# Attention head pipeline: PSUM banks reassigned (two transpose banks, one bank shared by the V and output projections), per-engine order rebuilt, three heads peeled before the loop

A Trainium2 kernel in raw Bass, reviewed for correctness before it was run.

## The reference

~~~python
import numpy as np
import jax
import jax.numpy as jnp
def _softmax(x, axis=-1):
    return jax.nn.softmax(x, axis=axis)
def _gelu(x):
    return jax.nn.gelu(x, approximate=True)
def _silu(x):
    return jax.nn.silu(x)
def _sigmoid(x):
    return jax.nn.sigmoid(x)
def _layernorm(x, axis=-1, eps=1e-05):
    m = jnp.mean(x, axis=axis, keepdims=True)
    v = jnp.var(x, axis=axis, keepdims=True)
    return (x - m) / jnp.sqrt(v + eps)
def _scatter_add(tgt, idx, src, axis=0):
    return tgt.at[idx].add(src)
def _segment_sum(src, seg, n):
    return jax.ops.segment_sum(src, seg, n)
kernel_name = 'mk_adaln_d1_jaxref_r8_d61b3a'
def setup_inputs(seed: int=0):
    np.random.seed(seed)
    _w = jnp.asarray
    def _L0_attn_setup():
        import jax, jax.numpy as jnp
        import numpy as np
        INFTY_APPROX = 1e+30
        ROTARY_BASE = 10000.0
        ATTN_SCALE = 1.0 / 128.0
        def rope(x):
            T, D = (x.shape[-2], x.shape[-1])
            half = D // 2
            pos = jnp.arange(T, dtype=jnp.float32)[:, None]
            freqs = jnp.power(ROTARY_BASE, -jnp.arange(half, dtype=jnp.float32) / half)[None, :]
            rad = pos * freqs
            cos = jnp.cos(rad).astype(x.dtype)
            sin = jnp.sin(rad).astype(x.dtype)
            even, odd = jnp.split(x, 2, axis=-1)
            r_even = even * cos - odd * sin
            r_odd = even * sin + odd * cos
            return jnp.concatenate([r_even, r_odd], axis=-1)
        key = jax.random.key(seed)
        ks = jax.random.split(key, 5)
        B, T, M, H, D = (2, 256, 256, 16, 128)
        stddev = M ** (-0.5)
        return {'x': jax.random.normal(ks[0], (B, T, M), dtype=jnp.float32), 'wq': stddev * jax.random.normal(ks[1], (M, H, D), dtype=jnp.float32), 'wk': stddev * jax.random.normal(ks[2], (M, H, D), dtype=jnp.float32), 'wv': stddev * jax.random.normal(ks[3], (M, H, D), dtype=jnp.float32), 'wo': stddev * jax.random.normal(ks[4], (H, D, M), dtype=jnp.float32)}
    _L0_attn_in = _L0_attn_setup()
    def _L0_ffn_setup():
        import jax, jax.numpy as jnp
        import numpy as np
        B, S, H, E, K, I = (2, 128, 256, 32, 8, 96)
        key = jax.random.key(seed)
        ks = jax.random.split(key, 5)
        scaled = lambda k, shp, fan: jax.random.normal(k, shp, jnp.float32) * fan ** (-0.5)
        return {'hidden_states': jax.random.normal(ks[0], (B, S, H), jnp.float32), 'router_w': scaled(ks[1], (E, H), H), 'w_gate': scaled(ks[2], (E, H, I), H), 'w_up': scaled(ks[3], (E, H, I), H), 'w_down': scaled(ks[4], (E, I, H), I)}
    _L0_ffn_in = _L0_ffn_setup()
    _L0_c = _w((lambda *s: np.random.randn(*s).astype(np.float32) * 0.05)(4, 256))
    _L0_wmod = _w((lambda *s: np.random.randn(*s).astype(np.float32) * 0.05)(256, 6 * 256) * 256 ** (-0.5))
    _d = {'L0_attn_x': _L0_attn_in['x'], 'L0_attn_wq': _L0_attn_in['wq'], 'L0_attn_wk': _L0_attn_in['wk'], 'L0_attn_wv': _L0_attn_in['wv'], 'L0_attn_wo': _L0_attn_in['wo'], 'L0_ffn_router_w': _L0_ffn_in['router_w'], 'L0_ffn_w_gate': _L0_ffn_in['w_gate'], 'L0_ffn_w_up': _L0_ffn_in['w_up'], 'L0_ffn_w_down': _L0_ffn_in['w_down'], 'L0_c': _L0_c, 'L0_wmod': _L0_wmod}
    _x0 = _d['L0_attn_x']
    _d['L0_attn_x'] = jax.random.normal(jax.random.fold_in(jax.random.key(seed), 1), (4, 512, 256), dtype=_x0.dtype)
    del _x0
    return _d
def reference(L0_attn_x, L0_attn_wq, L0_attn_wk, L0_attn_wv, L0_attn_wo, L0_ffn_router_w, L0_ffn_w_gate, L0_ffn_w_up, L0_ffn_w_down, L0_c, L0_wmod):
    def _L0_attn_ref(x, wq, wk, wv, wo):
        import jax, jax.numpy as jnp
        import numpy as np
        INFTY_APPROX = 1e+30
        ROTARY_BASE = 10000.0
        ATTN_SCALE = 1.0 / 128.0
        def rope(x):
            T, D = (x.shape[-2], x.shape[-1])
            half = D // 2
            pos = jnp.arange(T, dtype=jnp.float32)[:, None]
            freqs = jnp.power(ROTARY_BASE, -jnp.arange(half, dtype=jnp.float32) / half)[None, :]
            rad = pos * freqs
            cos = jnp.cos(rad).astype(x.dtype)
            sin = jnp.sin(rad).astype(x.dtype)
            even, odd = jnp.split(x, 2, axis=-1)
            r_even = even * cos - odd * sin
            r_odd = even * sin + odd * cos
            return jnp.concatenate([r_even, r_odd], axis=-1)
        T = x.shape[1]
        q = jnp.einsum('bim,mhd->bhid', x, wq)
        k = jnp.einsum('bim,mhd->bhid', x, wk)
        v = jnp.einsum('bim,mhd->bhid', x, wv)
        q = rope(q)
        k = rope(k)
        mult = jnp.asarray(ATTN_SCALE ** 0.5, dtype=x.dtype)
        s = jnp.einsum('bhid,bhjd->bhij', q * mult, k * mult)
        i = jnp.arange(T)[:, None]
        j = jnp.arange(T)[None, :]
        mask = jnp.less(i, j).astype(s.dtype)[None, None, :, :]
        s = s - jnp.asarray(INFTY_APPROX, dtype=s.dtype) * mask
        p = jax.nn.softmax(s, axis=-1)
        o = jnp.einsum('bhij,bhjd->bhid', p, v)
        r = jnp.einsum('bhid,hdm->bim', o, wo)
        return r
    def _L0_ffn_ref(hidden_states, router_w, w_gate, w_up, w_down):
        import jax, jax.numpy as jnp
        import numpy as np
        B, S, H, E, K, I = (2, 128, 256, 32, 8, 96)
        Bq, Sq, Hd = hidden_states.shape
        x = hidden_states.reshape(-1, Hd)
        logits = x @ router_w.T
        probs = jax.nn.softmax(logits.astype(jnp.float32), axis=-1)
        rw, sel = jax.lax.top_k(probs, K)
        rw = rw / jnp.sum(rw, axis=-1, keepdims=True)
        rw = rw.astype(x.dtype)
        def body(acc, operand):
            e, wg, wu, wd = operand
            w_e = jnp.sum(jnp.where(sel == e, rw, jnp.zeros_like(rw)), axis=-1)
            h = jax.nn.silu(x @ wg) * (x @ wu)
            return (acc + h @ wd * w_e[:, None], None)
        acc0 = jnp.zeros_like(x)
        acc, _ = jax.lax.scan(body, acc0, (jnp.arange(E), w_gate, w_up, w_down))
        return acc.reshape(Bq, Sq, Hd)
    x = L0_attn_x
    mod = (_silu(L0_c) @ L0_wmod).reshape(L0_c.shape[0], 6, 1, -1)
    sa, ca, ga, sb, cb, gb = (mod[:, 0], mod[:, 1], mod[:, 2], mod[:, 3], mod[:, 4], mod[:, 5])
    ga = (2 * (ga >= 0) - 1) * jnp.maximum(jnp.abs(ga), 0.25)
    gb = (2 * (gb >= 0) - 1) * jnp.maximum(jnp.abs(gb), 0.25)
    h = _layernorm(x, axis=-1) * (1 + ca) + sa
    x = x + ga * _L0_attn_ref(h, L0_attn_wq, L0_attn_wk, L0_attn_wv, L0_attn_wo)
    h = _layernorm(x, axis=-1) * (1 + cb) + sb
    x = x + gb * _L0_ffn_ref(h, L0_ffn_router_w, L0_ffn_w_gate, L0_ffn_w_up, L0_ffn_w_down)
    return x
_drawn_inputs = setup_inputs
def setup_inputs(seed=0):
    import zlib
    import numpy as np
    out = dict(_drawn_inputs(seed))
    spreads = {}
    factors = {'L0_attn_wq': 7.871, 'L0_attn_wk': 7.798}
    for name, (base, spread) in spreads.items():
        noise = np.random.default_rng([zlib.crc32(name.encode()), seed]).standard_normal(out[name].shape)
        drawn = base * np.exp(spread * noise) if base else spread * noise
        out[name] = jnp.asarray(drawn.astype(out[name].dtype))
    for name, factor in factors.items():
        out[name] = (out[name] * factor).astype(out[name].dtype)
    return out
~~~

## The kernel before

This version passed the check below.

Parts that the change does not touch are left out, as marked.

~~~python
import numpy as np
import concourse.bass as bass
from concourse import mybir
from contextlib import ExitStack
F32 = mybir.dt.float32
F32R = mybir.dt.float32r
BF16 = mybir.dt.bfloat16
ALU = mybir.AluOpType
ACT = mybir.ActivationFunctionType
AX = mybir.AxisListType
P = 128
B, T, M = 4, 512, 256
H, D = 16, 128
E, I, TOPK = 32, 96, 8
N = B * T
NT = N // P
TB = T // P
C = M // P
HEADS = B * H
PAIRS = H // 2
PER_PAIR = 2 * B
LOOPS = PAIRS - 1
FIRST = 2
CH = E * I // P
STEPS = CH * B
GROUP = 3
PER_GROUP = GROUP * B
GROUPS = CH // GROUP
FIRST_STEP = 3
EPS = 1e-5
KS = 3 * E
QB = [3, 2, 1, 0]
SA, CA, GA, SB_, CB, GB = range(6)
Y_CREDIT = 4
ADD_CREDIT = 1
def build(nc, x, xT, cT, wmod, rwT, rope, ident, identb, maskb, selb, wqk, wv, wo, wgu, wd, outT):
    ctx = ExitStack()
    with ctx:
        def sb(name, shape, dt=F32):
            return ctx.enter_context(nc.sbuf_tensor(name, shape, dt))
        def sem(name):
            return ctx.enter_context(nc.semaphore(name))
        accT = sb("accT", [P, C, N])
        hT_hi = sb("hT_hi", [P, C, N], F32R)
        hT_lo = sb("hT_lo", [P, C, N], F32R)
        xn = sb("xn", [P, NT, M])
        id_f = sb("id_f", [P, P])
# ... lines 48 to 53 left out
        mod = sb("mod", [P, 6 * C, B])
        gate = sb("gate", [P, 2, C, B])
        gsign = sb("gsign", [P, 2, C, B])
        gabs = sb("gabs", [P, 2, C, B])
# ... lines 58 to 66 left out
        def ab(name, shape, dt=F32):
            return att.enter_context(nc.sbuf_tensor(name, shape, dt))
# ... lines 69 to 75 left out
        v_lo = ab("v_lo", [P, C, 2 * D], F32R)
        o_hi = ab("o_hi", [P, 2, M], F32R)
        o_lo = ab("o_lo", [P, 2, M], F32R)
        cosx = ab("cosx", [P, 2, T])
        sinx = ab("sinx", [P, 2, T])
# ... lines 81 to 101 left out
        w_f = sb("w_f", [P, NT, E])
        w_r = sb("w_r", [P, NT, E])
        w_b = sb("w_b", [P, NT, 3, E], BF16)
        gu_hi = sb("gu_hi", [P, GROUP, C, 2, P], F32R)
        gu_lo = sb("gu_lo", [P, GROUP, C, 2, P], F32R)
        d_hi = sb("d_hi", [P, GROUP, M], F32R)
        d_lo = sb("d_lo", [P, GROUP, M], F32R)
        sil = sb("sil", [P, 2, T])
        silw = sb("silw", [P, 2, T])
        hv = sb("hv", [P, 2, T])
        hv_hi = sb("hv_hi", [P, 2, T], F32R)
        hv_lo = sb("hv_lo", [P, 2, T], F32R)
        PS = ctx.enter_context(nc.psum_tensor("PS", [P, 8, T], F32))
        QKp = PS[:, 0:2, :]
        Sp = PS[:, 2:4, :]
        Tp = PS[:, 4, :]
        Op = PS[:, 5, :]
        Yp = PS[:, 6, :]
        Vp = PS[:, 7, :]
        ld_x = sem("ld_x")
        ld_c = sem("ld_c")
        ld_mod = sem("ld_mod")
        ld_const = sem("ld_const")
        ld_acc = sem("ld_acc")
        ld_qk = sem("ld_qk")
        ld_v = sem("ld_v")
        ld_o = sem("ld_o")
        ld_e = [sem(f"ld_e{j}") for j in range(GROUP)]
        stored = sem("stored")
        dve_step = sem("dve_step")
        silu_c = sem("silu_c")
        mod_done = sem("mod_done")
        mod_ready = sem("mod_ready")
        var_ready = sem("var_ready")
# ... lines 136 to 157 left out
        turned = sem("turned")
        pt_out = sem("pt_out")
        v_done = sem("v_done")
        v_out = sem("v_out")
        pv_done = sem("pv_done")
        ao_hi_done = sem("ao_hi_done")
        ao_lo_done = sem("ao_lo_done")
        projected = sem("projected")
        added = sem("added")
        x1_turned = sem("x1_turned")
        logits_done = sem("logits_done")
# ... lines 169 to 185 left out
        block = ctx.enter_context(nc.Block())
        def reach(eng, s, v):
            if not isinstance(v, int) or v > 0:
                eng.wait_ge(s, v)
        def cols(b):
            return slice(b * T, (b + 1) * T)
        @block.sync
        def _(sp):
# ... lines 194 to 203 left out
            sp.dma_start(mask_b[:, :], maskb).then_inc(ld_const, 16)
            sp.dma_start(accT[:, :, :], xT).then_inc(ld_acc, 16)
            sp.dma_start(rw_sb[:, :, :], rwT).then_inc(ld_const, 16)
            sp.dma_start(sel_b[:, :], selb).then_inc(ld_const, 16)
# ... lines 208 to 223 left out
            for b in range(B):
                sp.wait_ge(y_added, STEPS - B + b + 1)
                sp.dma_start(outT[:, :, cols(b)], accT[:, :, cols(b)]).then_inc(stored, 16)
            sp.wait_ge(stored, 16 * B)
        @block.tensor
        def _(pe):
            def mm3(out, hi, lo, rhs_hi, rhs_lo, k, n):
                nc.tensor.matmul(out, hi, rhs_hi, start=(k == 0), stop=False)
                nc.tensor.matmul(out, hi, rhs_lo, start=False, stop=False)
                return nc.tensor.matmul(out, lo, rhs_hi, start=False, stop=(k == n - 1))
            pe.wait_ge(ld_mod, 16)
            pe.wait_ge(silu_c, 1)
            for q in range(6 * C):
                for c in range(C):
                    last = nc.tensor.matmul(Op[:, q * B:(q + 1) * B], wmod_sb[:, c, q * P:(q + 1) * P],
                                            c_silu[:, c, :], start=(c == 0), stop=(c == C - 1))
            last.then_inc(mod_done, 1)
            def turn_h(r, i):
                b, c = divmod(i, C)
                reach(pe, normed_x, NT * r + (b + 1) * TB)
                reach(pe, h_ready, B * C * r + i - 3 if i >= 4 else 0)
                for t in range(TB):
                    last = nc.tensor.transpose(PS[:, 4 + i % 4 - (4 if r else 0), t * P:(t + 1) * P],
                                               xn[:, b * TB + t, c * P:(c + 1) * P], id_f[:, :])
                last.then_inc(ln_turned, 1)
            pe.wait_ge(ld_const, 16 * 6)
            pe.wait_ge(mod_ready, 1)
            for i in range(B * C):
                turn_h(0, i)
            def proj_qk(j, b, k):
                for c in range(C):
                    last = mm3(QKp[:, k], qk_hi[:, j, c, k], qk_lo[:, j, c, k],
                               hT_hi[:, c, cols(b)], hT_lo[:, c, cols(b)], c, C)
                last.then_inc(qk_done, 1)
            def proj_v(b, half):
                for t in range(2):
                    tok = slice(b * T + (2 * half + t) * P, b * T + (2 * half + t + 1) * P)
                    for c in range(C):
                        last = mm3(Vp[:, t * 2 * D:(t + 1) * 2 * D], hT_hi[:, c, tok], hT_lo[:, c, tok],
                                   v_hi[:, c, :], v_lo[:, c, :], c, C)
                last.then_inc(v_done, 1)
            def attend_v(par, j, upar):
                for kt in range(TB):
                    last = nc.tensor.matmul(Op[:, kt * P:T], vals[:, upar, kt, j * D:(j + 1) * D],
                                            probT[:, par, kt, kt * P:T], start=(kt == 0), stop=(kt == TB - 1))
                last.then_inc(pv_done, 1)
            def proj_o(upar, c):
                for j in range(2):
                    last = mm3(Yp, o_hi[:, j, c * P:(c + 1) * P], o_lo[:, j, c * P:(c + 1) * P],
                               ao_hi[:, upar, j, :], ao_lo[:, upar, j, :], j, 2)
                last.then_inc(projected, 1)
            def head(base, s, last_heads=False):
                m = base + s
                par = s % 2
                def score(o):
                    qb = QB[o]
                    w = max(qb + 1, 2) * P
                    if o == 0:
                        pe.wait_ge(rot_lo_done, m * 2 + 2)
                    reach(pe, exped, m * 4 + (o - 1) if not isinstance(m, int) or m * 4 + o - 1 > 0 else 0)
                    q = slice(qb * P, (qb + 1) * P)
                    mm3(Sp[:, o % 2, 0:w], rot_hi[:, par, 0, q], rot_lo[:, par, 0, q],
                        rot_hi[:, par, 1, 0:w], rot_lo[:, par, 1, 0:w], 0, 2)
                    nc.tensor.matmul(Sp[:, o % 2, q], id_b[:, :], mask_b[:, :],
                                     start=False, stop=True).then_inc(scored, 1)
                def turn(o):
                    qb = QB[o]
                    pe.wait_ge(scaled, m * 4 + (o + 1))
                    reach(pe, pt_out, m * 4 + o)
                    for kt in range(qb + 1):
                        last = nc.tensor.transpose(Tp[:, kt * P:(kt + 1) * P],
                                                   prob[:, qb, kt * P:(kt + 1) * P], id_f[:, :])
                    last.then_inc(turned, 1)
                more = not last_heads or s < HEADS - 1
                nxt = (s + 1) % PER_PAIR
                nj, nb = nxt % 2, nxt // 2
                def qk(k):
                    if not more:
                        return
                    if k == 0 and nxt < 2:
                        pe.wait_ge(wlo_qk, base // 4 + ((s + 1) // 4 + nj + 1) if isinstance(base, int)
                                   else pair * 2 + ((s + 1) // PER_PAIR * 2 + nj + 1))
                    pe.wait_ge(roped, m * 2 + (k + 1))
                    proj_qk(nj, nb, k)
                pair = base_pair[0]
                score(0)
                score(1)
                qk(0)
                score(2)
                turn(0)
                qk(1)
                turn(1)
                score(3)
                if not isinstance(m, int) or m >= 1:
                    pe.wait_ge(pt_out, m * 4)
                    pe.wait_ge(v_out, m + (1 if s % 2 == 0 else 0) + 0 if s % 2 == 0 else m + 1)
                    reach(pe, ao_lo_done, m - 1 if not isinstance(m, int) or m > 1 else 0)
                    attend_v(1 - par, (s - 1) % 2, ((s - 1) // 2) % 2)
                turn(2)
                if not last_heads or s < HEADS - 2:
                    v = (s + 2) % PER_PAIR
                    if v == 0:
                        pe.wait_ge(wlo_v, (s + 2) // PER_PAIR + 1 if isinstance(base, int) else pair + ((s + 2) // PER_PAIR + 1))
                    pe.wait_ge(v_out, m + 2)
                    proj_v(v // 2, v % 2)
                turn(3)
                if not isinstance(m, int) or m >= 2:
                    y_stage(m - 2, s - 2, pair)
            def y_stage(y, s, pair):
                if s % PER_PAIR == 0:
                    pe.wait_ge(wlo_o, s // PER_PAIR + 1 if isinstance(y, int) else pair + (s // PER_PAIR + 1))
                pe.wait_ge(ao_lo_done, y + (2 - s % 2))
                pe.wait_ge(added, y + ADD_CREDIT)
                proj_o((s // 2) % 2, s % 2)
            base_pair = [0]
            pe.sem_inc(projected, Y_CREDIT)
            pe.wait_ge(h_lo, C)
            pe.wait_ge(wlo_qk, 1)
            proj_qk(0, 0, 0)
            proj_qk(0, 0, 1)
            pe.wait_ge(h_ready, B * C)
            pe.wait_ge(wlo_v, 1)
            for half in range(2):
                reach(pe, v_out, half)
                proj_v(0, half)
            pe.wait_ge(h_lo, B * C)
            for m in range(FIRST):
                head(0, m)
            with pe.Fori(0, LOOPS) as p:
                base_pair[0] = p
                for s in range(FIRST, FIRST + PER_PAIR):
                    head(p * PER_PAIR, s)
            base_pair[0] = 0
            for s in range(FIRST + LOOPS * PER_PAIR, HEADS):
                head(0, s, last_heads=True)
            pe.wait_ge(pt_out, 4 * HEADS)
            pe.wait_ge(ao_lo_done, HEADS - 1)
            attend_v(1, 1, 1)
            for y in range(HEADS - 2, HEADS):
                y_stage(y, y, 0)
            for b in range(B):
                pe.wait_ge(added, HEADS - (B - 1 - b) * 2 + ADD_CREDIT)
                if b == 3:
                    pe.wait_ge(ao_lo_done, HEADS)
                for t in range(TB):
                    i = b * TB + t
                    for c in range(C):
                        last = nc.tensor.transpose(PS[:, i // 2, (i % 2) * M + c * P:(i % 2) * M + (c + 1) * P],
                                                   accT[:, c, i * P:(i + 1) * P], id_f[:, :])
                last.then_inc(x1_turned, 1)
            pe.wait_ge(normed_x, 2 * NT)
# ... lines 375 to 377 left out
            for i in range(NT):
                for c in range(C):
                    last = nc.tensor.matmul(PS[:, 4, i * E:(i + 1) * E], h2_f[:, c, i * P:(i + 1) * P],
                                            rw_sb[:, c, :], start=(c == 0), stop=(c == C - 1))
            last.then_inc(logits_done, 1)
            pe.wait_ge(w_split, 1)
            for i in range(NT):
                wps = PS[:, 5 + i // 8, :].bitcast(BF16)
                last = nc.tensor.transpose(wps[0:KS, (i % 8) * P:(i % 8 + 1) * P],
                                           w_b[:, i].rearrange("p s e -> p (s e)"), id_b[:, :])
            last.then_inc(wT_done, 1)
            def gate_up(j, b, k, t):
                bank = (0 if k == 0 else 2) + t % 2
                for c in range(C):
                    last = mm3(PS[:, bank], gu_hi[:, j, c, k], gu_lo[:, j, c, k],
                               hT_hi[:, c, cols(b)], hT_lo[:, c, cols(b)], c, C)
                return last
            def down(j, par):
                for c in range(C):
                    last = mm3(PS[:, 6 + c], d_hi[:, j, c * P:(c + 1) * P], d_lo[:, j, c * P:(c + 1) * P],
                               hv_hi[:, par], hv_lo[:, par], 0, 1)
                last.then_inc(down_done, 1)
            def step(base, s, grp):
                t = base + s
                j, b = (s // B) % GROUP, s % B
                if b == 0:
                    pe.wait_ge(wlo_e, grp + (s // B + 1) if isinstance(base, int) else grp * GROUP + (s // B + 1))
                reach(pe, sil_done, t - 1)
                gate_up(j, b, 0, s).then_inc(g_done, 1)
                reach(pe, silw_done, t - 1)
                if isinstance(base, int):
                    sel = sel_b[:, (s // B) * P:(s // B + 1) * P]
                else:
                    sel = sel_b[:, bass.ds(grp * (GROUP * P) + (s // B) * P, P)]
                nc.tensor.matmul(PS[:, 4 + s % 2], sel, wT_b[:, cols(b)],
                                 start=True, stop=True).then_inc(wb_done, 1)
                reach(pe, hv_done, t - 1)
                gate_up(j, b, 1, s).then_inc(u_done, 1)
                if not isinstance(t, int) or t >= 1:
                    pe.wait_ge(hv_lo_done, t)
                    reach(pe, y_added, t - 1)
                    down(((s - 1) // B) % GROUP, (s - 1) % 2)
            pe.wait_ge(wT_ready, 1)
# ... lines 421 to 432 left out
        def _(act):
            act.wait_ge(ld_c, 16)
            nc.scalar.activation(c_silu[:, :, :], c_sb[:, :, :], ACT.Silu).then_inc(silu_c, 1)
            def split_qk(j, n, used):
                act.wait_ge(ld_qk, n)
                reach(act, qk_done, used)
                nc.scalar.activation(qk_hi[:, j], raw_qk[:, j], ACT.Copy).then_inc(whi_qk, 1)
            def split_v(n, used):
                act.wait_ge(ld_v, n)
                reach(act, v_done, used)
                nc.scalar.activation(v_hi[:, :, :], raw_v[:, :, :], ACT.Copy).then_inc(whi_v, 1)
            def split_o(n, used):
                act.wait_ge(ld_o, n)
                reach(act, projected, used)
                nc.scalar.activation(o_hi[:, :, :], raw_o[:, :, :], ACT.Copy).then_inc(whi_o, 1)
            split_qk(0, 32, 0)
            split_qk(1, 32, 0)
            split_v(16, 0)
            def h_high(r):
                for i in range(B * C):
                    b, c = divmod(i, C)
                    act.wait_ge(h_ready, B * C * r + i + 1)
                    src = h_f[:, i % 4] if r == 0 else h2_f[:, c, cols(b)]
                    nc.scalar.activation(hT_hi[:, c, cols(b)], src, ACT.Copy).then_inc(h_hi, 1)
            act.wait_ge(var_ready, 1)
            nc.scalar.activation(std[:, :], std[:, :], ACT.Sqrt).then_inc(std_ready, 1)
            h_high(0)
            def v_copy(v, s):
                act.wait_ge(v_done, v + 1)
                if not isinstance(v, int) or v >= 4:
                    act.wait_ge(pv_done, v - (2 + s % 2))
                nc.scalar.activation(vals[:, (s // 2) % 2, 2 * (s % 2):2 * (s % 2) + 2, :],
                                     Vp.rearrange("p (t d) -> p t d", t=2), ACT.Copy).then_inc(v_out, 1)
            def head(base, s, pair, last_heads=False):
                m = base + s
                par = s % 2
                def exp(o):
                    qb = QB[o]
                    w = (qb + 1) * P
                    act.wait_ge(maxed, m * 4 + (o + 1))
                    reach(act, turned, m * 4 + (o - 3) if not isinstance(m, int) or m > 0 else 0)
                    nc.scalar.activation(prob[:, qb, 0:w], Sp[:, o % 2, 0:w], ACT.Exp, bias=negmax[:, par, o:o + 1],
                                         accum_out=rowsum[:, par, o:o + 1]).then_inc(exped, 1)
                def pt_copy(o):
                    qb = QB[o]
                    act.wait_ge(turned, m * 4 + (o + 1))
                    reach(act, pv_done, m - 1 if not isinstance(m, int) or m > 1 else 0)
                    nc.scalar.activation(probT[:, par, 0:qb + 1, qb * P:(qb + 1) * P],
                                         Tp[:, 0:(qb + 1) * P].rearrange("p (k q) -> p k q", q=P),
                                         ACT.Copy).then_inc(pt_out, 1)
                if not last_heads:
                    nl = s // PER_PAIR
                    r = s % PER_PAIR
                    if r == 6:
                        split_v(pair * 16 + 16 * (nl + 2), pair * 8 + 8 * (nl + 1))
                        split_qk(0, pair * 32 + 32 * (nl + 2), pair * 16 + (16 * nl + 14))
                    if r == 7:
                        split_qk(1, pair * 32 + 32 * (nl + 2), pair * 16 + (16 * nl + 16))
                if s % PER_PAIR == 2:
                    nl = s // PER_PAIR
                    split_o(pair * 16 + 16 * (nl + 1), pair * 8 + (8 * nl + Y_CREDIT))
                exp(0)
                exp(1)
                pt_copy(0)
                exp(2)
                pt_copy(1)
                more = not last_heads or s < HEADS - 1
                if more:
                    rot_high(m + 1, s + 1, 0)
                exp(3)
                if not isinstance(m, int) or m >= 1:
                    out_high(m - 1, s - 1)
                pt_copy(2)
                if more:
                    rot_high(m + 1, s + 1, 1)
                if not last_heads or s < HEADS - 2:
                    v_copy(m + 2, s + 2)
                pt_copy(3)
            def rot_high(h, s, k):
                act.wait_ge(rotated, h * 2 + (k + 1))
                reach(act, scored, h * 4 - 4 if not isinstance(h, int) or h > 1 else 0)
                nc.scalar.activation(rot_hi[:, s % 2, k], rot_f[:, k], ACT.Copy).then_inc(rot_hi_done, 1)
            def out_high(h, s):
                act.wait_ge(pv_done, h + 1)
                act.wait_ge(projected, h + (Y_CREDIT - 2 - s % 2))
                nc.scalar.activation(ao_hi[:, (s // 2) % 2, s % 2, :], Op, ACT.Copy).then_inc(ao_hi_done, 1)
            rot_high(0, 0, 0)
            rot_high(0, 0, 1)
            for half in range(2):
                v_copy(half, half)
            for m in range(FIRST):
                head(0, m, 0)
            with act.Fori(0, LOOPS) as p:
                for s in range(FIRST, FIRST + PER_PAIR):
                    head(p * PER_PAIR, s, p)
            for s in range(FIRST + LOOPS * PER_PAIR, HEADS):
                head(0, s, 0, last_heads=True)
            out_high(HEADS - 1, HEADS - 1)
            act.wait_ge(var_ready, 2)
            nc.scalar.activation(std[:, :], std[:, :], ACT.Sqrt).then_inc(std_ready, 1)
# ... lines 533 to 535 left out
            def split_e(j, n, used):
                act.wait_ge(ld_e[j], n)
                reach(act, down_done, used)
                nc.scalar.activation(gu_hi[:, j], raw_gu[:, j], ACT.Copy)
                nc.scalar.activation(d_hi[:, j], raw_d[:, j], ACT.Copy).then_inc(whi_e, 1)
            def silu(t, s):
                act.wait_ge(g_done, t + 1)
                reach(act, silw_done, t - 1)
                nc.scalar.activation(sil[:, s % 2], PS[:, s % 2], ACT.Silu).then_inc(sil_done, 1)
            def high(t, s):
                act.wait_ge(hv_done, t + 1)
                reach(act, down_done, t - 1)
                nc.scalar.activation(hv_hi[:, s % 2], hv[:, s % 2], ACT.Copy).then_inc(hv_hi_done, 1)
            def step(base, s, grp, end=False):
                t = base + s
                silu(t, s)
                high(t, s)
                q = s // B + 2
                if s % B == 1 and not (end and q >= CH):
                    split_e(q % GROUP, grp * 32 + 32 * (q // GROUP + 1), base + (s - 1))
            split_e(0, 32, 0)
# ... lines 557 to 565 left out
        def _(dve):
# ... lines 567 to 587 left out
            def modulate(r):
                sh, sc = (SA, CA) if r == 0 else (SB_, CB)
                for i in range(B * C):
                    b, c = divmod(i, C)
                    dve.wait_ge(ln_turned, B * C * r + i + 1)
                    if r == 0:
                        reach(dve, h_lo, i - 3)
                    dst = h_f[:, i % 4] if r == 0 else h2_f[:, c, cols(b)]
                    nc.vector.tensor_scalar(dst, PS[:, 4 + i % 4 - (4 if r else 0)], mod[:, sc * C + c, b:b + 1],
                                            mod[:, sh * C + c, b:b + 1], ALU.mult, ALU.add).then_inc(h_ready, 1)
            dve.wait_ge(ld_x, 16)
            variances(lambda i: xn[:, i, :], 0)
            dve.wait_ge(mod_done, 1)
            settle(nc.vector.tensor_copy(mod[:, :, :], Op[:, 0:6 * C * B].rearrange("p (q b) -> p q b", b=B)))
            for n, s in enumerate((CA, CB)):
                nc.vector.tensor_scalar(mod[:, s * C:(s + 1) * C, :], mod[:, s * C:(s + 1) * C, :], 1.0, None, ALU.add)
# ... lines 604 to 612 left out
            settle(nc.vector.tensor_scalar(gabs[:, :], gabs[:, :], 0.25, None, ALU.max))
            nc.vector.tensor_tensor(gate[:, :], gabs[:, :], gsign[:, :], ALU.mult).then_inc(mod_ready, 1)
            dve.wait_ge(mod_ready, 1)
            norm(lambda i: xn[:, i, :], 0)
            modulate(0)
            def rope_cos(h, s, k):
                dve.wait_ge(qk_done, h * 2 + (k + 1))
                reach(dve, rotated, h * 2 + (k - 1) if not isinstance(h, int) or h > 0 else 0)
                nc.vector.tensor_tensor(cosx[:, k], QKp[:, k], rope_sb[:, k], ALU.mult)
            def rope_sin(h, s, k):
                nc.vector.tensor_tensor(sinx[0:64, k], QKp[64:128, k], rope_sb[64:128, 2 + k], ALU.mult)
                nc.vector.tensor_tensor(sinx[64:128, k], QKp[0:64, k], rope_sb[0:64, 2 + k],
                                        ALU.mult).then_inc(roped, 1)
            def out_low(h, s):
                dve.wait_ge(ao_hi_done, h + 1)
                u, j = (s // 2) % 2, s % 2
                nc.vector.tensor_tensor(ao_lo[:, u, j, :], Op, ao_hi[:, u, j, :].bitcast(F32),
                                        ALU.subtract).then_inc(ao_lo_done, 1)
            def add_y(y, s):
                b, c = (s // 2) % B, s % 2
                dve.wait_ge(projected, y + (1 + Y_CREDIT))
                nc.vector.scalar_tensor_tensor(accT[:, c, cols(b)], Yp, gate[:, 0, c, b:b + 1], accT[:, c, cols(b)],
                                               ALU.mult, ALU.add).then_inc(added, 1)
            def head(base, s, last_heads=False):
                m = base + s
                par = s % 2
                def row_max(o):
                    w = (QB[o] + 1) * P
                    dve.wait_ge(scored, m * 4 + (o + 1))
                    nc.vector.tensor_reduce(negmax[:, par, o:o + 1], Sp[:, o % 2, 0:w], AX.X, ALU.max,
                                            negate=True).then_inc(maxed, 1)
                def scale(o):
                    qb = QB[o]
                    w = (qb + 1) * P
                    dve.wait_ge(exped, m * 4 + (o + 1))
                    nc.vector.reciprocal(rinv[:, par, o:o + 1], rowsum[:, par, o:o + 1]).then_inc(inverted, 1)
                    dve.wait_ge(inverted, m * 4 + (o + 1))
                    nc.vector.tensor_scalar(prob[:, qb, 0:w], prob[:, qb, 0:w], rinv[:, par, o:o + 1], None,
                                            ALU.mult).then_inc(scaled, 1)
                more = not last_heads or s < HEADS - 1
                row_max(0)
                row_max(1)
                scale(0)
                if more:
                    rope_cos(m + 1, s + 1, 0)
                scale(1)
                if more:
                    rope_sin(m + 1, s + 1, 0)
                row_max(2)
                if more:
                    rope_cos(m + 1, s + 1, 1)
                    rope_sin(m + 1, s + 1, 1)
                row_max(3)
                scale(2)
                scale(3)
                if not isinstance(m, int) or m >= 1:
                    out_low(m - 1, s - 1)
                if not isinstance(m, int) or m >= 2:
                    add_y(m - 2, s - 2)
            dve.sem_inc(added, ADD_CREDIT)
            dve.wait_ge(ld_const, 16 * 6)
            dve.wait_ge(ld_acc, 16)
            for k in range(2):
                rope_cos(0, 0, k)
                rope_sin(0, 0, k)
            for m in range(FIRST):
                head(0, m)
            with dve.Fori(0, LOOPS) as p:
                for s in range(FIRST, FIRST + PER_PAIR):
                    head(p * PER_PAIR, s)
            for s in range(FIRST + LOOPS * PER_PAIR, HEADS):
                head(0, s, last_heads=True)
            out_low(HEADS - 1, HEADS - 1)
            for y in range(HEADS - 2, HEADS):
                add_y(y, y)
            x1 = lambda i: PS[:, i // 2, (i % 2) * M:(i % 2 + 1) * M]
            variances(x1, 1)
            norm(x1, 1)
            modulate(1)
            dve.wait_ge(logits_done, 1)
            lg = PS[:, 4, :].rearrange("p (i e) -> p i e", e=E)
            settle(nc.vector.tensor_reduce(lmax[:, :], lg, AX.X, ALU.max))
            nc.vector.tensor_tensor(logit[:, :, :], lg, lmax[:, :].unsqueeze(2).to_broadcast([P, NT, E]),
                                    ALU.subtract).then_inc(shifted, 1)
            dve.wait_ge(ex_done, 1)
            for i in range(NT):
                last = nc.vector.max(top[:, i, :], ex[:, i, :])
            settle(last)
# ... lines 701 to 713 left out
            dve.wait_ge(wT_done, 1)
            wps = PS[0:KS, 5:7, :].bitcast(BF16)
            nc.vector.tensor_copy(wT_b[:, :].rearrange("k (a n) -> k a n", a=2), wps).then_inc(wT_ready, 1)
            def weigh(t, s):
                dve.wait_ge(sil_done, t + 1)
                dve.wait_ge(wb_done, t + 1)
                nc.vector.tensor_tensor(silw[:, s % 2], PS[:, 4 + s % 2], sil[:, s % 2], ALU.mult).then_inc(silw_done, 1)
            def times_up(t, s):
                dve.wait_ge(u_done, t + 1)
                dve.wait_ge(silw_done, t + 1)
                reach(dve, hv_lo_done, t - 1)
                nc.vector.tensor_tensor(hv[:, s % 2], PS[:, 2 + s % 2], silw[:, s % 2], ALU.mult).then_inc(hv_done, 1)
            def add_down(t, s):
                b = s % B
                dve.wait_ge(down_done, t + 1)
                for c in range(C):
                    last = nc.vector.scalar_tensor_tensor(accT[:, c, cols(b)], PS[:, 6 + c], gate[:, 1, c, b:b + 1],
                                                          accT[:, c, cols(b)], ALU.mult, ALU.add)
                last.then_inc(y_added, 1)
            def step(base, s):
                t = base + s
                weigh(t, s)
                times_up(t, s)
                if not isinstance(t, int) or t >= 1:
                    add_down(t - 1, s - 1)
            for t in range(FIRST_STEP):
# ... lines 740 to 747 left out
        def _(pool):
# ... lines 749 to 756 left out
            def low_o(n):
                pool.wait_ge(whi_o, n)
                low(o_lo[:, :, :], raw_o[:, :, :], o_hi[:, :, :]).then_inc(wlo_o, 1)
            def h_low(r):
                for i in range(B * C):
                    b, c = divmod(i, C)
                    pool.wait_ge(h_hi, B * C * r + i + 1)
                    src = h_f[:, i % 4] if r == 0 else h2_f[:, c, cols(b)]
                    low(hT_lo[:, c, cols(b)], src, hT_hi[:, c, cols(b)]).then_inc(h_lo, 1)
            low_qk(0, 1)
            low_qk(1, 2)
            low_v(1)
            h_low(0)
            def rotate(h, s, k):
# ... lines 771 to 773 left out
                low(rot_lo[:, s % 2, k], rot_f[:, k], rot_hi[:, s % 2, k]).then_inc(rot_lo_done, 1)
            def head(base, s, pair, last_heads=False):
                m = base + s
                nl = s // PER_PAIR
                r = s % PER_PAIR
                if not last_heads:
                    if r == 6:
                        low_v(pair + (nl + 2))
                        low_qk(0, pair * 2 + (2 * nl + 3))
                    if r == 7:
                        low_qk(1, pair * 2 + (2 * nl + 4))
                if r == 2:
                    low_o(pair + (nl + 1))
                if not last_heads or s < HEADS - 1:
                    rotate(m + 1, s + 1, 0)
                    rotate(m + 1, s + 1, 1)
            rotate(0, 0, 0)
            rotate(0, 0, 1)
            for m in range(FIRST):
                head(0, m, 0)
            with pool.Fori(0, LOOPS) as p:
                for s in range(FIRST, FIRST + PER_PAIR):
                    head(p * PER_PAIR, s, p)
            for s in range(FIRST + LOOPS * PER_PAIR, HEADS):
                head(0, s, 0, last_heads=True)
            h_low(1)
            def low_e(j, n):
                pool.wait_ge(whi_e, n)
                low(gu_lo[:, j], raw_gu[:, j], gu_hi[:, j])
                low(d_lo[:, j], raw_d[:, j], d_hi[:, j]).then_inc(wlo_e, 1)
            def step(base, s, grp, end=False):
                t = base + s
                pool.wait_ge(hv_hi_done, t + 1)
                low(hv_lo[:, s % 2], hv[:, s % 2], hv_hi[:, s % 2]).then_inc(hv_lo_done, 1)
                q = s // B + 2
                if s % B == 1 and not (end and q >= CH):
                    low_e(q % GROUP, grp * GROUP + (q + 1))
            low_e(0, 1)
# ... lines 812 to 819 left out
def kernel(L0_attn_x, L0_attn_wq, L0_attn_wk, L0_attn_wv, L0_attn_wo, L0_ffn_router_w,
# ... lines 821 to 836 left out
    q_i, k_i = np.arange(P)[:, None], np.arange(P)[None, :]
    qk = np.stack([wq, wk], 0).reshape(2, C, P, PAIRS, 2, D)
    gu = np.stack([wg, wu], 0).transpose(0, 2, 1, 3).reshape(2, C, P, CH, P)
    arrays = {
# ... lines 841 to 849 left out
        "selb": np.tile(np.repeat(np.eye(E), I, axis=1), (3, 1)).astype(bf),
        "wqk": qk.transpose(3, 4, 2, 1, 0, 5),
        "wv": wv.reshape(C, P, PAIRS, 2 * D).transpose(2, 1, 0, 3),
        "wo": wo.reshape(PAIRS, 2, D, M).transpose(0, 2, 1, 3),
# ... lines 854 to 858 left out
    aps = [nc.dram_tensor(k, v.shape, mybir.dt.from_np(v.dtype), kind="ExternalInput").ap() for k, v in arrays.items()]
    outT = nc.dram_tensor("outT", (P, C, N), F32, kind="ExternalOutput").ap()
# ... lines 861 to 865 left out
~~~

## The change

The change gives the transposed probabilities two PSUM banks, so that TensorE can turn one query block while ScalarE copies out the previous one. The bank for this comes from letting the V projection and the output projection share `VYp`. The head body is reordered on TensorE, ScalarE and VectorE: the next head's Q/K projection and rotary work move forward, the previous head's PV product moves ahead of `score(2)`, and `add_y` is delayed by one head. `FIRST` becomes 3 so that every looped head can do all of its delayed work.

~~~diff
--- before.py
+++ after.py
@@ -19,9 +19,9 @@
 HEADS = B * H
 PAIRS = H // 2
 PER_PAIR = 2 * B
 LOOPS = PAIRS - 1
-FIRST = 2
+FIRST = 3
 CH = E * I // P
 STEPS = CH * B
 GROUP = 3
 PER_GROUP = GROUP * B
@@ -113,12 +113,11 @@
         hv_lo = sb("hv_lo", [P, 2, T], F32R)
         PS = ctx.enter_context(nc.psum_tensor("PS", [P, 8, T], F32))
         QKp = PS[:, 0:2, :]
         Sp = PS[:, 2:4, :]
-        Tp = PS[:, 4, :]
-        Op = PS[:, 5, :]
-        Yp = PS[:, 6, :]
-        Vp = PS[:, 7, :]
+        Tp = PS[:, 4:6, :]
+        Op = PS[:, 6, :]
+        VYp = PS[:, 7, :]
         ld_x = sem("ld_x")
         ld_c = sem("ld_c")
         ld_mod = sem("ld_mod")
         ld_const = sem("ld_const")
@@ -258,9 +257,9 @@
             def proj_v(b, half):
                 for t in range(2):
                     tok = slice(b * T + (2 * half + t) * P, b * T + (2 * half + t + 1) * P)
                     for c in range(C):
-                        last = mm3(Vp[:, t * 2 * D:(t + 1) * 2 * D], hT_hi[:, c, tok], hT_lo[:, c, tok],
+                        last = mm3(VYp[:, t * 2 * D:(t + 1) * 2 * D], hT_hi[:, c, tok], hT_lo[:, c, tok],
                                    v_hi[:, c, :], v_lo[:, c, :], c, C)
                 last.then_inc(v_done, 1)
             def attend_v(par, j, upar):
                 for kt in range(TB):
@@ -268,9 +267,9 @@
                                             probT[:, par, kt, kt * P:T], start=(kt == 0), stop=(kt == TB - 1))
                 last.then_inc(pv_done, 1)
             def proj_o(upar, c):
                 for j in range(2):
-                    last = mm3(Yp, o_hi[:, j, c * P:(c + 1) * P], o_lo[:, j, c * P:(c + 1) * P],
+                    last = mm3(VYp, o_hi[:, j, c * P:(c + 1) * P], o_lo[:, j, c * P:(c + 1) * P],
                                ao_hi[:, upar, j, :], ao_lo[:, upar, j, :], j, 2)
                 last.then_inc(projected, 1)
             def head(base, s, last_heads=False):
                 m = base + s
@@ -288,11 +287,11 @@
                                      start=False, stop=True).then_inc(scored, 1)
                 def turn(o):
                     qb = QB[o]
                     pe.wait_ge(scaled, m * 4 + (o + 1))
-                    reach(pe, pt_out, m * 4 + o)
+                    reach(pe, pt_out, m * 4 + (o - 1) if not isinstance(m, int) or m > 0 else o - 1)
                     for kt in range(qb + 1):
-                        last = nc.tensor.transpose(Tp[:, kt * P:(kt + 1) * P],
+                        last = nc.tensor.transpose(Tp[:, o % 2, kt * P:(kt + 1) * P],
                                                    prob[:, qb, kt * P:(kt + 1) * P], id_f[:, :])
                     last.then_inc(turned, 1)
                 more = not last_heads or s < HEADS - 1
                 nxt = (s + 1) % PER_PAIR
@@ -305,36 +304,39 @@
                                    else pair * 2 + ((s + 1) // PER_PAIR * 2 + nj + 1))
                     pe.wait_ge(roped, m * 2 + (k + 1))
                     proj_qk(nj, nb, k)
                 pair = base_pair[0]
+                qk(0)
                 score(0)
                 score(1)
-                qk(0)
+                qk(1)
+                if not isinstance(m, int) or m >= 1:
+                    pe.wait_ge(pt_out, m * 4)
+                    pe.wait_ge(v_out, m + 1)
+                    reach(pe, ao_lo_done, m - 1 if not isinstance(m, int) or m > 1 else 0)
+                    attend_v(1 - par, (s - 1) % 2, ((s - 1) // 2) % 2)
                 score(2)
                 turn(0)
-                qk(1)
-                turn(1)
                 score(3)
-                if not isinstance(m, int) or m >= 1:
-                    pe.wait_ge(pt_out, m * 4)
-                    pe.wait_ge(v_out, m + (1 if s % 2 == 0 else 0) + 0 if s % 2 == 0 else m + 1)
-                    reach(pe, ao_lo_done, m - 1 if not isinstance(m, int) or m > 1 else 0)
-                    attend_v(1 - par, (s - 1) % 2, ((s - 1) // 2) % 2)
-                turn(2)
                 if not last_heads or s < HEADS - 2:
                     v = (s + 2) % PER_PAIR
                     if v == 0:
                         pe.wait_ge(wlo_v, (s + 2) // PER_PAIR + 1 if isinstance(base, int) else pair + ((s + 2) // PER_PAIR + 1))
+                    if not isinstance(m, int) or m >= 3:
+                        pe.wait_ge(added, m + (ADD_CREDIT - 2))
                     pe.wait_ge(v_out, m + 2)
                     proj_v(v // 2, v % 2)
+                turn(1)
+                turn(2)
                 turn(3)
                 if not isinstance(m, int) or m >= 2:
-                    y_stage(m - 2, s - 2, pair)
-            def y_stage(y, s, pair):
+                    y_stage(m - 2, s - 2, pair, last_heads)
+            def y_stage(y, s, pair, last_heads=False):
                 if s % PER_PAIR == 0:
                     pe.wait_ge(wlo_o, s // PER_PAIR + 1 if isinstance(y, int) else pair + (s // PER_PAIR + 1))
                 pe.wait_ge(ao_lo_done, y + (2 - s % 2))
                 pe.wait_ge(added, y + ADD_CREDIT)
+                pe.wait_ge(v_out, min(y + 5, HEADS) if isinstance(y, int) else y + 5)
                 proj_o((s // 2) % 2, s % 2)
             base_pair = [0]
             pe.sem_inc(projected, Y_CREDIT)
             pe.wait_ge(h_lo, C)
@@ -461,9 +463,9 @@
                 act.wait_ge(v_done, v + 1)
                 if not isinstance(v, int) or v >= 4:
                     act.wait_ge(pv_done, v - (2 + s % 2))
                 nc.scalar.activation(vals[:, (s // 2) % 2, 2 * (s % 2):2 * (s % 2) + 2, :],
-                                     Vp.rearrange("p (t d) -> p t d", t=2), ACT.Copy).then_inc(v_out, 1)
+                                     VYp.rearrange("p (t d) -> p t d", t=2), ACT.Copy).then_inc(v_out, 1)
             def head(base, s, pair, last_heads=False):
                 m = base + s
                 par = s % 2
                 def exp(o):
@@ -477,9 +479,9 @@
                     qb = QB[o]
                     act.wait_ge(turned, m * 4 + (o + 1))
                     reach(act, pv_done, m - 1 if not isinstance(m, int) or m > 1 else 0)
                     nc.scalar.activation(probT[:, par, 0:qb + 1, qb * P:(qb + 1) * P],
-                                         Tp[:, 0:(qb + 1) * P].rearrange("p (k q) -> p k q", q=P),
+                                         Tp[:, o % 2, 0:(qb + 1) * P].rearrange("p (k q) -> p k q", q=P),
                                          ACT.Copy).then_inc(pt_out, 1)
                 if not last_heads:
                     nl = s // PER_PAIR
                     r = s % PER_PAIR
@@ -490,24 +492,24 @@
                         split_qk(1, pair * 32 + 32 * (nl + 2), pair * 16 + (16 * nl + 16))
                 if s % PER_PAIR == 2:
                     nl = s // PER_PAIR
                     split_o(pair * 16 + 16 * (nl + 1), pair * 8 + (8 * nl + Y_CREDIT))
+                more = not last_heads or s < HEADS - 1
                 exp(0)
                 exp(1)
+                if more:
+                    rot_high(m + 1, s + 1, 0)
+                if not isinstance(m, int) or m >= 1:
+                    out_high(m - 1, s - 1)
                 pt_copy(0)
                 exp(2)
-                pt_copy(1)
-                more = not last_heads or s < HEADS - 1
-                if more:
-                    rot_high(m + 1, s + 1, 0)
                 exp(3)
-                if not isinstance(m, int) or m >= 1:
-                    out_high(m - 1, s - 1)
-                pt_copy(2)
                 if more:
                     rot_high(m + 1, s + 1, 1)
                 if not last_heads or s < HEADS - 2:
                     v_copy(m + 2, s + 2)
+                pt_copy(1)
+                pt_copy(2)
                 pt_copy(3)
             def rot_high(h, s, k):
                 act.wait_ge(rotated, h * 2 + (k + 1))
                 reach(act, scored, h * 4 - 4 if not isinstance(h, int) or h > 1 else 0)
@@ -630,9 +632,9 @@
                                         ALU.subtract).then_inc(ao_lo_done, 1)
             def add_y(y, s):
                 b, c = (s // 2) % B, s % 2
                 dve.wait_ge(projected, y + (1 + Y_CREDIT))
-                nc.vector.scalar_tensor_tensor(accT[:, c, cols(b)], Yp, gate[:, 0, c, b:b + 1], accT[:, c, cols(b)],
+                nc.vector.scalar_tensor_tensor(accT[:, c, cols(b)], VYp, gate[:, 0, c, b:b + 1], accT[:, c, cols(b)],
                                                ALU.mult, ALU.add).then_inc(added, 1)
             def head(base, s, last_heads=False):
                 m = base + s
                 par = s % 2
@@ -649,27 +651,27 @@
                     dve.wait_ge(inverted, m * 4 + (o + 1))
                     nc.vector.tensor_scalar(prob[:, qb, 0:w], prob[:, qb, 0:w], rinv[:, par, o:o + 1], None,
                                             ALU.mult).then_inc(scaled, 1)
                 more = not last_heads or s < HEADS - 1
+                if not isinstance(m, int) or m >= 3:
+                    add_y(m - 3, s - 3)
+                if more:
+                    rope_cos(m + 1, s + 1, 0)
+                    rope_sin(m + 1, s + 1, 0)
                 row_max(0)
                 row_max(1)
+                if more:
+                    rope_cos(m + 1, s + 1, 1)
                 scale(0)
                 if more:
-                    rope_cos(m + 1, s + 1, 0)
+                    rope_sin(m + 1, s + 1, 1)
                 scale(1)
-                if more:
-                    rope_sin(m + 1, s + 1, 0)
                 row_max(2)
-                if more:
-                    rope_cos(m + 1, s + 1, 1)
-                    rope_sin(m + 1, s + 1, 1)
+                if not isinstance(m, int) or m >= 1:
+                    out_low(m - 1, s - 1)
                 row_max(3)
                 scale(2)
                 scale(3)
-                if not isinstance(m, int) or m >= 1:
-                    out_low(m - 1, s - 1)
-                if not isinstance(m, int) or m >= 2:
-                    add_y(m - 2, s - 2)
             dve.sem_inc(added, ADD_CREDIT)
             dve.wait_ge(ld_const, 16 * 6)
             dve.wait_ge(ld_acc, 16)
             for k in range(2):
@@ -681,8 +683,9 @@
                 for s in range(FIRST, FIRST + PER_PAIR):
                     head(p * PER_PAIR, s)
             for s in range(FIRST + LOOPS * PER_PAIR, HEADS):
                 head(0, s, last_heads=True)
+            add_y(HEADS - 3, HEADS - 3)
             out_low(HEADS - 1, HEADS - 1)
             for y in range(HEADS - 2, HEADS):
                 add_y(y, y)
             x1 = lambda i: PS[:, i // 2, (i % 2) * M:(i % 2 + 1) * M]
~~~

## The check

The check is the build for the chip, then a run in the instruction-level simulator with its race detector on. The run must end, and the outputs must be finite and agree with the reference within bounds. The ways it can end:

A. it passes
B. a data race: two accesses to the same memory (SBUF, PSUM or DRAM) that nothing orders, a PSUM bank conflict among them
C. a semaphore race: a wait that different increments can meet, or an increment or clear that is not ordered with a wait and can change what the wait sees
D. deadlock or hang: instructions wait on each other for ever, whether the build finds the cycle, the simulator stops, or the run times out
E. NaN or inf turns up in an output or on the way
F. wrong values: finite, but they differ from the reference by more than the check allows
G. a read of memory that was never written or still holds another tile's data, or an access out of bounds
H. the build refuses the kernel: no space, an operand or instruction that the hardware rules do not allow, or a check of the builder such as low-precision accumulation
I. the chip stops the program with an error

## The review, before the run

The Trainium skill's PSUM page says two engines in one bank and quadrant at once collide even at different addresses, so each bank needs a full ordering. Below, m is the head index.

**Bank 7, `VYp`, the riskiest.** The cycle is `proj_v(m+2)`, `v_copy(m+2)`, `proj_o(m-2)`, then `add_y(m-2)` in VectorE's head m+1.
- `proj_o` after `v_copy`: `y + 5` with y = m-2 asks `v_out >= m+3`, which is `v_copy(m+2)`. ScalarE issues it before `pt_copy(1)`, so TensorE's `turn(1..3)` cannot block it. In the tail `min(y + 5, HEADS)` caps at 64, the true total.
- `proj_v` after `add_y`: `added >= m + (ADD_CREDIT - 2)` = m-1. Without the credit that is m-2 adds, so y = 0..m-3, and y_stage(m-3) was the last projection issued. For m < 3 no projection precedes. m = 3 asks for 2, which is `add_y(0)`.
- `proj_v` after the previous copy: `v_out >= m+2`. `proj_o` after the previous add: `added >= y + ADD_CREDIT`.

**Banks 4 and 5, `Tp`.** `turn(o)` now waits for `pt_out >= 4m + o - 1`. That is the copy two turns earlier in the same bank: pt_copy(2) and pt_copy(3) of m-1, then pt_copy(0) and pt_copy(1) of m. At m = 0 the values are -1, 0, 1, 2, and `reach` drops the first two.

**Bank 6, `Op`.** `attend_v(m-1)` waits for `ao_lo_done >= m-1`. `out_low` waits for `ao_hi_done`, so both readers are finished. The early modulation matmul also uses `Op`; `mod_ready` separates it from `turn_h`, and `h_ready >= B*C` separates `turn_h` from attention.

**Banks 0 to 3.** `qk(k)` waits for `roped >= 2m+k+1`. `score(o)` waits for the `exped` count two scores back. Both remain sufficient after the moves.

**Deadlock, walking head m.**
- TensorE reaches `attend_v` using only results of head m-1 or earlier: `roped 2m+2`, `rot_lo_done 2m+2`, `exped 4m`, `pt_out 4m`, `v_out m+1`, `ao_lo_done m-1`, and `wlo_qk` where `qk(0)` starts on new weights.
- VectorE's opening `add_y(m-3)` needs `projected >= m+2`, from the end of TensorE's head m-1. That y_stage needs `add_y(m-4)` and, for even y, `out_low(m-2)`, both in VectorE's head m-1.
- `rope_cos(m+1, 0)` needs `qk(0)`, now first on TensorE. `row_max(0)` follows, then `exp(0)`.
- `out_high(m-1)` needs `attend_v(m-1)`, which precedes `score(2)`. `pt_copy(0)` needs `turn(0)`, which needs `scale(0)`, `qk(1)` and `exp(0)`. `exp(3)` needs `row_max(3)` after `out_low(m-1)`, already fed by `out_high`. No cycle appears.

**SBUF reuse.** `vals` is guarded by `pv_done >= v - (2 + s % 2)`, `probT` by `pv_done >= m-1`, `prob` by `turned`, `rot_hi` by `scored >= 4h-4`, and `cosx` by `rotated`. Each still covers the last reader. `ao_hi` is held by `projected` until pair u-2 has been consumed.

**FIRST = 3.** The loop covers s = 3..10 and the tail 59..63.
- `split_o` and `low_o` run at s = 2 in the prologue and s = 10 in the loop, 1 + 7 = 8 times. At p = 0, s = 10 the wait is `projected >= 12`, eight real projections, finished in head 9.
- V and QK splits stay at s = 6 and 7.
- The `wlo_o` test fires at y = 0 and at s-2 = 8.
- `add_y` gets s-3 in 0..7, so batch and channel match. The tail adds 56..60, then 61, 62 and 63.

**Exit.** `out_low(63)` follows `add_y(61)` and needs only `attend_v(63)`, whose waits are met in head 63. The x1 transposes reuse banks 4 and 5 after `pt_out >= 256`, bank 6 after `ao_lo_done >= 64`, and bank 7 after `added >= 65`.

**Numerics.** Operands, dtypes and start/stop chains are unchanged. No other matmul interrupts a group in its bank.

The place of least trust is the shared `VYp`, with the unseen sync-engine loads behind it; those loads presumably key on weight counters whose order does not change.

A 83%, B 5%, C 2%, D 4%, E 1%, F 2%, G 1%, H 1%, I 1%

Forecast: A

## The result

The version passed the check.

## Which parts matter

Each of these was run through the same check:

- the change without its part at lines 309 to 337 (from `score(0)`) of the kernel before: deadlocked ("DeadlockException: Deadlock detected! / simulate(): machine quiescent with 60 timeline(s) still parked — deadlock: /   core 0 I-104: parked on SemWait { wait: SyncWait { sync_type: semaphore, id: 128, ant_name: Some("wlo_o"), wait_mode: sem_ge_reg, wait_value: None, wait_reg: Some("SP_tmp_82") }, receive_overhead_ns: 0 }")

## Why

The change gives `VYp` two writers' worth of work, overlaps `Tp`, and permutes three engines' head bodies together. The pass holds because each reuse keeps a count, and because the three orders fit each other.

**Order across engines, shown by a run.** With the TensorE part left out, the check deadlocks. That run had the old TensorE head order (and old `y_stage`) beside the new VectorE and ScalarE bodies; the new `turn` was kept.

By reading, the ring closes in head 0:
- Old TensorE order: `score(0)`, `score(1)`, `qk(0)`, `score(2)`, `turn(0)`, then `qk(1)`.
- New VectorE order: `row_max(1)`, `rope_cos(m + 1, s + 1, 1)`, then `scale(0)`.
- TensorE is the waiter at `turn(0)`, which asks `scaled >= 1`. The increment is in `scale(0)`, behind `rope_cos(1, 1, 1)`.
- VectorE is the waiter at that `rope_cos`, which asks `qk_done >= 4`. TensorE has given 3: two before the heads and `qk(0)`. The fourth is `qk(1)`, behind `turn(0)`.

The message names a wait on `wlo_o`. That fits as a consequence: `low_o` first runs in GpSimd's head 2, and GpSimd would stop at `rotate(1, 1, 1)`, since `rope_sin(1, 1, 1)` has not run. The wait inside `rotate` is among the lines left out, so this step is inferred. The message itself does not name the ring.

The new body puts `qk(1)` before `score(2)` and `turn(0)`, which opens it.

**Bank 7.** Per head the order is `proj_v(m+2)`, `v_copy(m+2)`, `proj_o(m-2)`, and `add_y(m-2)` in the next head.
- `pe.wait_ge(v_out, min(y + 5, HEADS) ...)` asks `m+3`, the copy of V part m+2. There are 64 copies, so an uncapped `y + 5` would hang from y = 60 on (not run).
- `pe.wait_ge(added, m + (ADD_CREDIT - 2))` is m-2 real adds, through `add_y(m-3)`. VectorE now does that add first in head m. In the printed order the line is not the sole guard: `turn(0)`, ahead of `proj_v`, waits for `scale(0)`, which VectorE issues after that add. Likewise `turn(3)`, ahead of `proj_o`, waits for `pt_copy(1)`, which ScalarE issues after `v_copy(m+2)`. So neither bank 7 wait is shown to be needed by itself (not run); each states its order without leaning on the transposes.

**Banks 4 and 5.** `turn(o)` asks `pt_out >= 4m + o - 1`, the copy two turns earlier in the same `o % 2` half. Keeping one `Tp` bank with this looser count would let a transpose meet an unfinished copy (not run).

**Bank 6.** `attend_v(m-1)` asks `ao_lo_done >= m-1`, and `out_low` follows `ao_hi_done`, so both readers of the previous product are finished.

**Peeling three heads.** Inside the loop, `not isinstance(m, int)` is always true, so `add_y(m - 3, s - 3)` is unconditional. With `FIRST = 2` its first trip would call it with y = -1. That asks `projected >= 4`, which the credit alone supplies, and it would add whatever bank 7 then held into `accT` (not run). `add_y(HEADS - 3, HEADS - 3)` after the loop supplies the add the delay leaves over.

**What stays unsettled.** The part left out held the order, the `added` wait and the `v_out` wait together. Its deadlock comes before any output projection, so it says nothing of either bank 7 wait by itself. Those rest on the counts and on the full version's pass. Whether the new order is faster is not shown.

## On a chip

No run on a chip is shown. The Trainium skill's PSUM page says that two engines in one bank and quadrant at once raise an error and can corrupt data, so bank 7 rests on the same semaphore counts there. The code gives those counts, but the pass does not show them under the chip's own timing.

## The review in hindsight

The forecast was right. The deciding step was the walk of head m across engines, above all the line that `pt_copy(0)` needs `turn(0)`, "which needs `scale(0)`, `qk(1)` and `exp(0)`". That is the dependency that closes into a ring in the run with the TensorE part left out. The review listed `qk(1)` among what `turn(0)` needs and concluded there was no cycle; the new order, with `qk(1)` ahead of `turn(0)`, bears that out.

The bank 7 counts were worked with real numbers, credit subtracted, including the cap at 64 and the first guarded head m = 3. The FIRST = 3 section counted the `split_o` and `low_o` runs and the tail adds, which a peel change can easily upset.

It ranked the shared `VYp` as the place of least trust. The run shown failed on engine order instead, but it removed the `VYp` waits in the same part, so it does not rank the two. The sync-engine loads were rightly marked as unseen and presumed.

## What to carry to other kernels

When work is moved forward on one in-order engine, list for each moved instruction what it waits on, and check that the supplying engine issues that before its own wait on anything behind the moved instruction. Reordering several engines is one change: the run with TensorE's new head order left out deadlocked. When two producers share a PSUM bank, write out the full cycle of writes and reads and match each wait to one step of it, subtracting any credit and checking the last values against the true total.
